# A change to a kernel

A Trainium2 kernel in raw Bass. Each change is traced through the code before it is run; then its result is given, and at the end why.

## The inputs

The reference program's inputs, by name, type and shape:

~~~text
L0_attn_x: float32 [8, 256, 256]
L0_attn_w_qkv: float32 [256, 768]
L0_attn_w_out: float32 [256, 256]
L0_attn_ln_scale: float32 [16]
L0_attn_ln_bias: float32 [16]
L0_ffn_gate_w: float32 [64, 256]
L0_ffn_experts_w1: float32 [64, 176, 256]
L0_ffn_experts_w2: float32 [64, 256, 176]
L0_ffn_shared_gate_up: float32 [704, 256]
L0_ffn_shared_down: float32 [256, 352]
L0_c: float32 [8, 256]
L0_wmod: float32 [256, 1536]
~~~

## The kernel

This version passes the check below. Parts that the changes do not touch are left out, as marked.

~~~python
from contextlib import ExitStack
import concourse.bass as bass
from concourse import mybir
ALU = mybir.AluOpType
ACT = mybir.ActivationFunctionType
F32 = mybir.dt.float32
F32R = mybir.dt.float32r
F16 = mybir.dt.float16
I32 = mybir.dt.int32
U32 = mybir.dt.uint32
AX_X = mybir.AxisListType.X
P = 128
B, N, E = 8, 256, 256
TOK = B * N
TILES = TOK // P
EC = E // P
HEADS, D = 16, 16
QK = 2 * E // P
GROUP = 512
TURNS = TOK // GROUP
S_RING, A_RING = 4, 3
UNITS = 16
TPG = GROUP // P
BPG = GROUP // N
NEXP, INNER, TOPK = 64, 176, 6
IC = 2
IP = INNER // IC
ROUTED_TILES = (TOK * TOPK + NEXP * (P - 1)) // P
RING = 4
SLOT_TILES = -(-ROUTED_TILES // RING) * RING
SHARED = 352
SH_CHUNKS = [(0, 128), (128, 128), (256, 96)]
EPS = 1e-5
CST = {}
# ... lines 35 to 39 left out
NCST = _at
HST = {}
_at = 0
for _name, _n in (("before", P), ("ones", P), ("exp_before", NEXP), ("exp_upto", NEXP),
                  ("tiles", SLOT_TILES), ("slots", P)):
    HST[_name] = (_at, _at + _n)
    _at += _n
NHST = _at
def build(nc, x, w_qkv, w_out, ln_cols, gate_t, w1_t, w2_t, gu_t, down_t, c_t, wmod, cst, hst, sel_d, out):
    with ExitStack() as ctx:
        def sb(name, shape, dt=F32):
            return ctx.enter_context(nc.sbuf_tensor(name, shape, dt))
        def sem(name):
            return ctx.enter_context(nc.semaphore(name))
        h2_dram = nc.dram_tensor("h2_rows", [TOK, E], F32, kind="Internal").ap()
        y_dram = nc.dram_tensor("expert_rows", [SLOT_TILES * P, E], F32, kind="Internal").ap()
        PS = ctx.enter_context(nc.psum_tensor("PS", [P, 8, 512], F32))
        cs = sb("cs", [P, NCST])
        hs = sb("hs", [P, NHST], F16)
        ln_col = sb("ln_col", [P, 2])
        wqkv_sb = sb("wqkv_sb", [P, EC, 3 * E])
        wout_sb = sb("wout_sb", [P, EC, E])
        gate_sb = sb("gate_sb", [P, EC, NEXP])
        mod_col = sb("mod_col", [P, 2, EC, B])
        mod_row = sb("mod_row", [P, B * 4 * E])
        x_all = sb("x_all", [P, TILES * E])
        h2T_all = sb("h2T_all", [P, EC, TOK])
        lg = sb("lg", [P, TILES * NEXP])
        mx = sb("mx", [P, TILES])
        zs = sb("zs", [P, TILES])
        p8 = sb("p8", [P, TILES, 8])
# ... lines 71 to 86 left out
        early_stack = ExitStack()
        def early(name, shape, dt=F32):
            return early_stack.enter_context(nc.sbuf_tensor(name, shape, dt))
        modulation_stack = ExitStack()
        def modulation(name, shape, dt=F32):
            return modulation_stack.enter_context(nc.sbuf_tensor(name, shape, dt))
        wmod_sb = modulation("wmod_sb", [P, EC, 6 * E])
        rows = modulation("rows", [B, 4, E])
        sel_sb = modulation("sel_sb", [B, B * P])
        cT = modulation("cT", [P, EC, B])
        silu_c = modulation("silu_c", [P, EC, B])
        rneg = modulation("rneg", [B, 2, E])
        rsgn = modulation("rsgn", [B, 2, E])
        modulation_stack.close()
        mod_now = early("mod_now", [P, 2, EC, BPG])
        st = early("st", [P, TPG, 6])
        mv = early("mv", [P, TPG, 2])
        sd = early("sd", [P, TPG])
        rstd = early("rstd", [P, TPG])
        xn = early("xn", [P, TPG, E])
        hT = early("hT", [P, EC, GROUP])
# ... lines 108 to 115 left out
        q_lo = early("q_lo", [P, 2, 2, GROUP], F32R)
        k_hi = early("k_hi", [P, 2, GROUP], F32R)
        k_lo = early("k_lo", [P, 2, GROUP], F32R)
        kk = early("kk", [P, 2, GROUP])
        v_sb = early("v_sb", [P, TPG, HEADS, D])
        va = early("va", [P, TPG, HEADS, 2, D + 1], F32R)
        s2 = early("s2", [P, S_RING, 2, 384])
        a_hi = early("a_hi", [P, A_RING, 2, 384], F32R)
        a_lo = early("a_lo", [P, A_RING, 2, 384], F32R)
        rows_av = early("rows_av", [2 * (D + 1), 2, 2, N])
        av = early("av", [P, 2 * 4, D + 1])
        rden = early("rden", [P, 2 * 4])
        o_sb = early("o_sb", [P, TPG, E])
        oT = early("oT", [P, 2, EC, P])
        gated = early("gated", [P, BPG, 2 * E])
        h2 = early("h2", [P, TPG, E])
        h2T = s2[:, 0:2, :, :].rearrange("p s r n -> p (s r n)")[:, 0:EC * GROUP].rearrange("p (c n) -> p c n", c=EC)
        early_stack.close()
        def late(name, shape, dt=F32):
            return ctx.enter_context(nc.sbuf_tensor(name, shape, dt))
        ex = late("ex", [P, TILES, NEXP])
        pr = late("pr", [P, TILES, NEXP + 2])
        rep = late("rep", [P, TILES, NEXP + 2])
        comb = late("comb", [P, TILES, NEXP])
        pos1 = late("pos1", [P, TILES, NEXP])
        mask = late("mask", [P, TILES, NEXP], F16)
        cum = late("cum", [P, TILES, NEXP], F16)
# ... lines 143 to 151 left out
        xgT = late("xgT", [P, 2, EC, P])
        w1b = late("w1b", [P, RING, EC, INNER])
        w2b = late("w2b", [IP, RING, IC, E])
        hx = late("hx", [IP, 2, IC, P])
        yb = late("yb", [P, RING, E])
        ki = late("ki", [P, 2, TOPK], U32)
        yg = late("yg", [P, 2, TOPK, E])
        acc = late("acc", [P, 2, E])
        def C(name, rows_=P):
            a, b = CST[name]
            return cs[0:rows_, a:b]
        def H(name, rows_=P):
            a, b = HST[name]
            return hs[0:rows_, a:b]
        ident = C("ident")
        s_wm = sem("modulation_weights_loaded")
# ... lines 168 to 170 left out
        s_x = sem("x_loaded")
        s_set = sem("buffers_set")
        s_silu = sem("silu_c_ready")
        s_modp = sem("mod_product")
        s_modc = sem("mod_columns")
        s_rowp = sem("rows_product")
        s_rows = sem("rows_ready")
        s_bc = sem("rows_broadcast")
        s_bce = sem("broadcast_copied")
        s_chain = sem("vector_steps")
        s_achain = sem("scalar_steps")
        s_turn = sem("vector_turn_steps")
        s_mv = sem("moments")
        s_sd = sem("deviation")
        s_xn = sem("normed")
# ... lines 186 to 221 left out
        s_h2d = sem("h2_stored")
        s_h2t = sem("h2_turned")
        s_h2T = sem("h2_turned_copied")
        s_h2k = sem("h2_turned_kept")
        s_lgp = sem("logits_product")
        s_lg = sem("logits_ready")
        s_ls = sem("logits_less_max")
# ... lines 229 to 262 left out
        s_wait = sem("waited")
        def then(eng, semaphore, value):
            eng.wait_ge(semaphore, value)
            eng.sem_inc(s_wait, 1)
        def project_out(pe, t, j):
            pe.wait_ge(s_oT, 4 * j + t + 1)
            for c in range(EC):
                last = nc.tensor.matmul(PS[:, 2 + t // 2, (t % 2) * E:(t % 2 + 1) * E], oT[:, t % 2, c, :],
                                        wout_sb[:, c, :], start=(c == 0), stop=(c == EC - 1))
            last.then_inc(s_ao, 1)
        def heads_norm(dve, j, idx, next_):
            v = nc.vector
            bb, f, par, _ = unit(2 * idx)
            dve.wait_ge(s_back, UNITS * j + 2 * idx + 2)
            if idx >= 1:
                dve.wait_ge(s_on, 8 * j + idx)
            o = PS[:, 6 + idx % 2, 0:2 * 4 * 2 * (D + 1)].rearrange("p (m a d) -> p m d a", a=2, d=D + 1)
            v.tensor_reduce(av[:, :, :], o, AX_X, ALU.add).then_inc(s_av4, 1)
            dve.wait_ge(s_av4, 8 * j + idx + 1)
            next_(v.reciprocal(rden[:, :], av[:, :, D]))
            dst = o_sb[:, 2 * bb:2 * bb + 2, f * P:(f + 1) * P].rearrange("p t (g a d) -> p t g a d", a=2, d=D)
            v.tensor_tensor(dst[:, :, :, par, :], av[:, :, 0:D].rearrange("p (t g) d -> p t g d", t=2),
                            rden[:, :].rearrange("p (t g) -> p t g", t=2).unsqueeze(3).broadcast_to([P, 2, 4, D]),
                            ALU.mult).then_inc(s_on, 1)
        def unit(n):
            return n // 8, n // 4 % 2, n // 2 % 2, n % 2
        N_W = 5
        block = ctx.enter_context(nc.Block())
        @block.sync
        def _(sp):
            sp.dma_start(cT[:, :, :], c_t.rearrange("(c p) b -> p c b", p=P)).then_inc(s_wm, 16)
            sp.dma_start(wmod_sb[:, :, :], wmod.rearrange("(c p) n -> p c n", p=P)).then_inc(s_wm, 16)
            sp.dma_start(sel_sb[:, :], sel_d).then_inc(s_wm, 16)
            sp.dma_start(cs[:, :], cst).then_inc(s_cst, 16)
            sp.dma_start(x_all[:, :].rearrange("p (t f) -> p t f", f=E),
                         x.rearrange("(t p) f -> p t f", p=P)).then_inc(s_x, 16)
            sp.dma_start(wqkv_sb[:, :, :], w_qkv.rearrange("(c p) n -> p c n", p=P)).then_inc(s_w, 16)
            sp.dma_start(ln_col[:, :], ln_cols).then_inc(s_w, 16)
            sp.dma_start(wout_sb[:, :, :], w_out.rearrange("(c p) n -> p c n", p=P)).then_inc(s_w, 16)
            sp.dma_start(gate_sb[:, :, :], gate_t.rearrange("(c p) n -> p c n", p=P)).then_inc(s_w, 16)
            sp.dma_start(hs[:, :], hst).then_inc(s_w, 16)
            with sp.Fori(0, TURNS) as j:
                then(sp, s_h2, 2 * j + 2)
                sp.dma_start(h2_dram[bass.ds(j * GROUP, GROUP), :].rearrange("(t p) f -> p t f", p=P),
                             h2[:, :, :]).then_inc(s_h2d, 16)
            sp.wait_ge(s_eo, 1)
            sp.wait_ge(s_h2d, 16 * TURNS + 16)
            sp.wait_ge(s_h2k, TURNS)
            sp.dma_start(gu_sb[:, :, :], gu_t.rearrange("(c p) n -> p c n", p=P)).then_inc(s_ws, 16)
            sp.dma_start(down_sb[:, 0:2, :], down_t[0:2 * P].rearrange("(c p) n -> p c n", p=P)).then_inc(s_ws, 16)
            sp.dma_start(down_sb[0:SHARED - 2 * P, 2, :], down_t[2 * P:SHARED]).then_inc(s_ws, 16)
            def load(tile, rnd, slot):
                e = sp.value_load(e_of[0:1, bass.ds(tile, 1)] if rnd is not None else e_of[0:1, tile:tile + 1],
                                  min_val=0, max_val=NEXP - 1)
                if rnd is not None:
                    then(sp, s_m1, tile - RING + 1)
                sp.dma_start(w1b[:, slot, :, :], w1_t[bass.ds(e, 1)].rearrange("a (c p) i -> p (a c) i", p=P))\
                    .then_inc(s_w1[slot], 16)
                if rnd is not None:
                    then(sp, s_m2, tile - RING + 1)
                sp.dma_start(w2b[:, slot, :, :], w2_t[bass.ds(e, 1)].rearrange("a (c p) h -> p (a c) h", p=IP))\
                    .then_inc(s_w2[slot], 16)
            for slot in range(RING):
                load(slot, None, slot)
            with sp.Fori(1, SLOT_TILES // RING) as r:
                for slot in range(RING):
                    load(r * RING + slot, r, slot)
            with sp.Fori(0, TILES // 2) as r:
                for b in range(2):
                    then(sp, s_final, 2 * r + b + 1)
                    sp.dma_start(out[bass.ds((2 * r + b) * P, P), :], acc[:, b, :]).then_inc(s_out[b], 16)
            for b in range(2):
                sp.wait_ge(s_out[b], 16 * (TILES // 2))
        @block.tensor
        def _(pe):
            mm = nc.tensor.matmul
            pe.wait_ge(s_silu, 1)
            pe.wait_ge(s_wm, 16 * 3)
            for kind in range(2):
                for c in range(EC):
                    at = (kind * EC + c) * B
                    for k in range(EC):
                        last = mm(PS[:, 0, at:at + B], wmod_sb[:, k, kind * E + c * P:kind * E + (c + 1) * P],
                                  silu_c[:, k, :], start=(k == 0), stop=(k == EC - 1))
            last.then_inc(s_modp, 1)
            for half in range(2):
                for k in range(EC):
                    last = mm(PS[0:B, 1 + half, :], silu_c[:, k, :],
                              wmod_sb[:, k, (2 + 2 * half) * E:(4 + 2 * half) * E], start=(k == 0), stop=(k == EC - 1))
            last.then_inc(s_rowp, 1)
            pe.wait_ge(s_rows, 1)
            pe.wait_ge(s_modc, 1)
            for b in range(B):
                for half in range(2):
                    n = 2 * b + half
                    if n >= 4:
                        pe.wait_ge(s_bce, n - 3)
                    mm(PS[:, 4 + n % 4, :], sel_sb[:, b * P:(b + 1) * P],
                       rows[:, 2 * half:2 * half + 2, :].rearrange("b k f -> b (k f)"),
                       start=True, stop=True).then_inc(s_bc, 1)
            pe.wait_ge(s_bce, 2 * B)
            pe.wait_ge(s_cst, 16)
            pe.wait_ge(s_w, 16 * N_W)
            with pe.Fori(0, TURNS) as j:
                for t in range(TPG):
                    pe.wait_ge(s_xn, TPG * j + t + 1)
                    for c in range(EC):
                        last = nc.tensor.transpose(PS[:, t // 2, c * N + t % 2 * P:c * N + (t % 2 + 1) * P], xn[:, t, c * P:(c + 1) * P], ident)
# ... lines 371 to 378 left out
                def values(t):
                    for k in range(EC):
                        last = mm(PS[:, t // 2, (t % 2) * E:(t % 2 + 1) * E], hT[:, k, t * P:(t + 1) * P],
                                  wqkv_sb[:, k, 2 * E:3 * E], start=(k == 0), stop=(k == EC - 1))
                    last.then_inc(s_v, 1)
                def centre(u):
                    pe.wait_ge(s_rope, 4 * j + u + 1)
                    if u >= 2:
                        pe.wait_ge(s_fin, 4 * j + u - 1)
                    mm(PS[:, 4 + u % 2, :], C("centre"), rc[:, u % 2, :], start=True, stop=False)
                    mm(PS[:, 4 + u % 2, :], C("centre_swap"), rs[:, u % 2, :], start=False, stop=True)\
                        .then_inc(s_cent, 1)
                def variance(u):
                    pe.wait_ge(s_sq, 4 * j + u + 1)
                    if u >= 2:
                        pe.wait_ge(s_qsd, 4 * j + u - 1)
                    mm(PS[:, 6 + u % 2, :], C("var"), sq[:, u % 2, :], start=True, stop=True).then_inc(s_var, 1)
                pe.wait_ge(s_hT, 4 * j + 4)
                proj(0)
                proj(1)
# ... lines 399 to 437 left out
                        def all_queries(a):
                            return bass.AP(a.tensor, a.offset, [list(a.ap[0]), [2 * P, 2], [1, P]])
# ... lines 440 to 507 left out
            def collect(n, b, first=False, final=False):
                pe.wait_ge(s_hot, n + 1)
                for k in range(TOPK):
                    last = mm(PS[:, 3, 0:SLOT_TILES], hot_s[:, b, k, :], hot_g[:, b, k, :],
                              start=(first and k == 0), stop=(final and k == TOPK - 1))
                last.then_inc(s_hotm, 1)
# ... lines 514 to 548 left out
            LOOPS = SLOT_TILES // RING - 1
            def step(g, q, r, **kw):
                turn(g + 1, q + (r + 1) // RING, (r + 1) % RING)
                inner(g, q + r // RING, r % RING)
                outer(g - 1, q + (r - 1) // RING, (r - 1) % RING, **kw)
# ... lines 554 to 562 left out
            pe.wait_ge(s_ws, 16 * 3)
            pe.wait_ge(s_h2k, TURNS)
            pe.wait_ge(s_yb, SLOT_TILES)
            def shared(j, first=False):
# ... lines 567 to 584 left out
            shared(0, first=True)
            with pe.Fori(1, TURNS) as j:
                shared(j)
        @block.scalar
        def _(act):
            a = nc.scalar.activation
            act.wait_ge(s_wm, 16 * 3)
            a(silu_c[:, :, :], cT[:, :, :], ACT.Silu).then_inc(s_silu, 1)
            for n in range(2 * B):
                act.wait_ge(s_bc, n + 1)
                a(mod_row[:, n * 2 * E:(n + 1) * 2 * E], PS[:, 4 + n % 4, :], ACT.Copy).then_inc(s_bce, 1)
            act.wait_ge(s_cst, 16)
            act.wait_ge(s_w, 16 * N_W)
            eps = C("eps")
            with act.Fori(0, TURNS) as j:
                act.wait_ge(s_mv, j + 1)
                a(sd[:, :], mv[:, :, 1], ACT.Sqrt, bias=eps).then_inc(s_sd, 1)
                act.wait_ge(s_now, j + 1)
                for bb in range(BPG):
                    act.wait_ge(s_xnT, 4 * j + 2 * bb + 2)
                    for c in range(EC):
                        a(hT[:, c, bb * N:(bb + 1) * N], PS[:, bb, c * N:(c + 1) * N], ACT.Identity,
                          bias=mod_now[:, 0, c, bb:bb + 1], scale=mod_now[:, 1, c, bb:bb + 1]).then_inc(s_hT, 1)
                def squares(u):
                    act.wait_ge(s_cent, 4 * j + u + 1)
                    if u >= 2:
                        act.wait_ge(s_var, 4 * j + u - 1)
                    a(sq[:, u % 2, :], PS[:, 4 + u % 2, :], ACT.Square).then_inc(s_sq, 1)
                def deviation(u):
                    act.wait_ge(s_var, 4 * j + u + 1)
                    if u >= 2:
                        act.wait_ge(s_fin, 4 * j + u - 1)
                    a(qsd[:, u % 2, :], PS[:, 6 + u % 2, :], ACT.Sqrt, bias=eps).then_inc(s_qsd, 1)
                def q_scale(u):
                    if u >= 1:
                        act.wait_ge(s_fin, 4 * j + u)
                    a(scaled[:, :], PS[:, 4 + u % 2, :], ACT.Identity, scale=ln_col[:, 0:1]).then_inc(s_scale, 1)
                def q_high(u):
                    act.wait_ge(s_fin, 4 * j + u + 1)
                    for par in range(2):
                        a(q_hi[:, par, u, :], q_sum[:, :], ACT.Identity, scale=C(("even", "odd")[par])).then_inc(s_qh, 1)
                def k_high(f):
                    act.wait_ge(s_kk, 2 * j + f + 1)
                    a(k_hi[:, f, :], kk[:, f, :], ACT.Identity).then_inc(s_kh, 1)
# ... lines 629 to 650 left out
                def high(n):
                    act.wait_ge(s_s4, UNITS * j + n + 1)
                    if n >= A_RING:
                        act.wait_ge(s_av, UNITS * j + n - A_RING + 1)
                    a(a_hi[:, n % A_RING, :, :], s2[:, n % S_RING, :, :], ACT.Identity).then_inc(s_hi, 1)
                def square(n):
                    act.wait_ge(s_sc, UNITS * j + n + 1)
                    if n >= S_RING:
                        act.wait_ge(s_lo, UNITS * j + n - S_RING + 1)
                    a(s2[:, n % S_RING, :, :], PS[:, 2 * (n % 2):2 * (n % 2) + 2, 0:384], ACT.Square).then_inc(s_s2, 1)
# ... lines 661 to 693 left out
            def store(tile, slot):
                act.wait_ge(s_yb, tile + 1)
                act.dma_start(y_dram[bass.ds(tile * P, P), :], yb[:, slot, :]).then_inc(s_yd[slot], 16)
            silu(0, 0, first=True)
            silu(1, 1, first=True)
# ... lines 699 to 722 left out
        def _(dve):
            v = nc.vector
            steps = [0]
            def link(ins):
                steps[0] += 1
                ins.then_inc(s_chain, 1)
                dve.wait_ge(s_chain, steps[0])
            dve.sem_inc(s_h2d, 16)
            dve.wait_ge(s_modp, 1)
            both = PS[:, 0, 0:2 * EC * B]
            v.tensor_copy(mod_col[:, 0, :, :].rearrange("p c b -> p (c b)"), both[:, 0:EC * B])
            v.tensor_scalar(mod_col[:, 1, :, :].rearrange("p c b -> p (c b)"), both[:, EC * B:2 * EC * B], 1.0, None,
                            ALU.add).then_inc(s_modc, 1)
            dve.wait_ge(s_rowp, 1)
            v.tensor_copy(rows[:, 0:2, :].rearrange("b k f -> b (k f)"), PS[0:B, 1, :])
            v.tensor_scalar(rows[:, 2, :], PS[0:B, 2, 0:E], 1.0, None, ALU.add)
            link(v.tensor_copy(rows[:, 3, :], PS[0:B, 2, E:2 * E]))
            gates = rows[:, 0:4:3, :]
            v.tensor_scalar(rneg[:, :, :], gates, -1.0, None, ALU.mult)
            link(v.tensor_scalar(rsgn[:, :, :], gates, 0.0, 2.0, ALU.is_ge, ALU.mult))
            link(v.tensor_tensor(rneg[:, :, :], gates, rneg[:, :, :], ALU.max))
            link(v.tensor_scalar(rneg[:, :, :], rneg[:, :, :], 0.25, None, ALU.max))
            link(v.tensor_scalar(rsgn[:, :, :], rsgn[:, :, :], -1.0, None, ALU.add))
            v.tensor_tensor(gates, rsgn[:, :, :], rneg[:, :, :], ALU.mult).then_inc(s_rows, 1)
            dve.wait_ge(s_x, 16)
            dve.wait_ge(s_cst, 16)
            dve.wait_ge(s_w, 16 * N_W)
            dve.wait_ge(s_modc, 1)
            dve.wait_ge(s_bce, 2 * B)
            v.memset(va[:, :, :, 0, D:D + 1].bitcast(F32).rearrange("p t h d -> p (t h) d"), 1.0)
            v.memset(va[:, :, :, 1, D:D + 1].bitcast(F32).rearrange("p t h d -> p (t h) d"), 0.0).then_inc(s_set, 1)
            PER = 24
            with dve.Fori(0, TURNS) as j:
                done = [0]
                def next_(ins):
                    done[0] += 1
                    ins.then_inc(s_turn, 1)
                    dve.wait_ge(s_turn, j * PER + done[0])
                def moments(ts):
                    for t in ts:
                        ins = v.bn_stats(st[:, t, :], x_all[:, bass.ds((TPG * j + t) * E, E)])
                    done[0] += 1
                    ins.then_inc(s_turn, 1)
                    then(dve, s_turn, j * PER + done[0])
                    for t in ts:
                        ins = v.bn_aggr(mv[:, t, :], st[:, t, :])
                    return ins
                moments(range(TPG)).then_inc(s_mv, 1)
                v.tensor_copy(mod_now[:, :, :, :].rearrange("p k c b -> p (k c) b"),
                              mod_col[:, :, :, :].rearrange("p k c b -> p (k c) b")[:, :, bass.ds(BPG * j, BPG)])\
# ... lines 773 to 775 left out
                for t in range(TPG):
                    v.tensor_scalar(xn[:, t, :], x_all[:, bass.ds((TPG * j + t) * E, E)], mv[:, t, 0:1],
                                    rstd[:, t:t + 1], ALU.subtract, ALU.mult).then_inc(s_xn, 1)
                cos = C("cos").unsqueeze(1).broadcast_to([P, BPG, N])
                sin = C("sin").unsqueeze(1).broadcast_to([P, BPG, N])
                def two(ap):
                    return ap.rearrange("p (b n) -> p b n", b=BPG)
                def rope(u):
# ... lines 784 to 786 left out
                    v.tensor_tensor(two(rc[:, u % 2, :]), two(PS[:, 2 + u % 2, :]), cos, ALU.mult)
                    v.tensor_tensor(two(rs[:, u % 2, :]), two(PS[:, 2 + u % 2, :]), sin, ALU.mult).then_inc(s_rope, 1)
                def q_shift(u):
                    dve.wait_ge(s_scale, 2 * j + u + 1)
# ... lines 791 to 793 left out
                    v.scalar_tensor_tensor(out=q_sum[:, :], in0=qsd[:, u % 2, :], scalar=ln_col[:, 1:2],
                                           in1=scaled[:, :], op0=ALU.mult, op1=ALU.add).then_inc(s_fin, 1)
                def q_low(u):
                    dve.wait_ge(s_qh, 4 * j + 2 * u + 2)
# ... lines 798 to 801 left out
                def k_norm(u):
                    dve.wait_ge(s_qsd, 4 * j + u + 1)
                    dve.wait_ge(s_fin, 4 * j + u)
                    next_(v.reciprocal(qrs[:, :], qsd[:, u % 2, :]))
                    v.tensor_tensor(kk[:, u - 2, :], PS[:, 4 + u % 2, :], qrs[:, :], ALU.mult).then_inc(s_fin, 1)
                rope(0)
                rope(1)
# ... lines 809 to 822 left out
                for n in range(UNITS):
                    dve.wait_ge(s_msk, UNITS * j + n + 1)
                    m = s2[:, n % S_RING, :, :].rearrange("p r n -> p (r n)")
                    v.tensor_tensor(m, m, m, ALU.mult).then_inc(s_s4, 1)
                    if n >= 1:
                        low(n - 1)
                    if n % 2 == 0 and n >= 6:
                        heads_norm(dve, j, n // 2 - 3, next_)
                low(UNITS - 1)
                for idx in range(UNITS // 2 - 3, UNITS // 2):
                    heads_norm(dve, j, idx, next_)
                for bb in range(BPG):
                    mrow = (BPG * j + bb) * 4 * E
                    def row(kind):
                        return mod_row[:, bass.ds(mrow + kind * E, E)].unsqueeze(1).broadcast_to([P, 2, E])
                    def tiles(ap):
                        return ap.rearrange("p (t f) -> p t f", t=2)
                    xs = tiles(x_all[:, bass.ds((TPG * j + 2 * bb) * E, 2 * E)])
                    dve.wait_ge(s_ao, 4 * j + 2 * bb + 2)
                    next_(v.tensor_tensor(tiles(gated[:, bb, :]), tiles(PS[:, 2 + bb, :]), row(0), ALU.mult))
                    v.tensor_tensor(xs, tiles(gated[:, bb, :]), xs, ALU.add).then_inc(s_turn, 1)
                    done[0] += 1
                    then(dve, s_turn, j * PER + done[0])
                    moments((2 * bb, 2 * bb + 1)).then_inc(s_mv2, 1)
                    dve.wait_ge(s_sd2, 2 * j + bb + 1)
                    next_(v.reciprocal(rstd[:, 2 * bb:2 * bb + 2], sd[:, 2 * bb:2 * bb + 2]))
                    if bb == 0:
# ... lines 850 to 853 left out
                    hh = h2[:, 2 * bb:2 * bb + 2, :]
                    ins.then_inc(s_turn, 1)
                    done[0] += 1
                    dve.wait_ge(s_turn, j * PER + done[0])
                    next_(v.tensor_tensor(hh, hh, row(2), ALU.mult))
                    v.tensor_tensor(hh, hh, row(1), ALU.add).then_inc(s_h2, 1)
                assert done[0] == PER, done[0]
            dve.wait_ge(s_lg, TURNS)
            v.memset(pr[:, :, NEXP:NEXP + 1], 8.0)
            v.memset(pr[:, :, NEXP + 1:NEXP + 2], 9.0)
            v.memset(cum[:, 0, :], 0.0)
            wide = [P, TILES, NEXP]
            lg3 = lg[:, :].rearrange("p (t e) -> p t e", t=TILES)
            link(v.tensor_reduce(mx[:, :], lg3, AX_X, ALU.max))
            v.tensor_tensor(ex[:, :, :], lg3, mx[:, :].unsqueeze(2).broadcast_to(wide), ALU.subtract).then_inc(s_ls, 1)
            dve.wait_ge(s_ex, 1)
            link(v.tensor_reduce(zs[:, :], ex[:, :, :], AX_X, ALU.add))
# ... lines 871 to 880 left out
            link(ins)
            v.tensor_scalar(mask[:, :, :], rep[:, :, 0:NEXP], -1.0, None, ALU.is_equal).then_inc(s_mask, 1)
            dve.wait_ge(s_mask, 1)
            for i in range(1, TILES):
                ins = v.tensor_tensor(cum[:, i, :], cum[:, i - 1, :], mask[:, i - 1, :], ALU.add)
                if i < TILES - 1:
                    link(ins)
            ins.then_inc(s_mask, 1)
            dve.wait_ge(s_n, 1)
            link(v.tensor_copy(n_col[:, :], PS[0:NEXP, 0, 0:1]))
# ... lines 891 to 896 left out
            link(v.tensor_copy(e_end[:, :], PS[0:NEXP, 3, 0:1]))
            v.tensor_scalar(e_cmp[:, :], H("tiles", NEXP), e_end[:, 0:1], None, ALU.is_ge).then_inc(s_ec, 1)
            dve.wait_ge(s_e, 1)
            link(v.tensor_scalar(e_row[:, :], PS[0:1, 4, 0:SLOT_TILES], float(NEXP - 1), None, ALU.min))
# ... lines 901 to 934 left out
            def copy_x(tile, slot, first=False):
                b = slot % 2
                dve.wait_ge(s_xt, tile + 1)
                if not first:
                    dve.wait_ge(s_m1, tile - 1)
                v.tensor_copy(xgT[:, b, :, :].rearrange("p c n -> p (c n)"), PS[:, b, 0:E]).then_inc(s_xT, 1)
            def copy_y(tile, rnd, slot, first=False):
                b = slot % 2
                dve.wait_ge(s_m2, tile + 1)
                if not first:
                    dve.wait_ge(s_yd[slot], 16 * rnd)
                v.tensor_copy(yb[:, slot, :], PS[:, 6 + b, 0:E]).then_inc(s_yb, 1)
            copy_x(0, 0, first=True)
# ... lines 948 to 963 left out
            link(v.tensor_tensor(comb[:, :, :], comb[:, :, :], mx[:, :].unsqueeze(2).broadcast_to(wide), ALU.mult))
            for k in range(TOPK):
                link(v.tensor_tensor(ex[:, :, :], pos1[:, :, :],
                                     slot8[:, :, k:k + 1].broadcast_to(wide), ALU.is_equal))
                link(v.tensor_tensor(ex[:, :, :], ex[:, :, :], comb[:, :, :], ALU.mult))
                link(v.tensor_reduce(wk[:, k, :], ex[:, :, :], AX_X, ALU.add))
            def combine(i, j, t, chain, first=False):
                b = t % 2
                rnd = 2 * j + t // 2
                dve.wait_ge(s_sp, i + 1)
                dve.wait_ge(s_yg[b], 16 * TOPK * (rnd + 1))
                if not first:
                    dve.wait_ge(s_out[b], 16 * rnd)
                for k in range(TOPK):
                    src = PS[:, 4 + t, 0:E] if k == 0 else acc[:, b, :]
                    ins = v.scalar_tensor_tensor(out=acc[:, b, :], in0=yg[:, b, k, :],
                                                 scalar=wk[:, k, bass.ds(i, 1)], in1=src,
                                                 op0=ALU.mult, op1=ALU.add)
                    if k < TOPK - 1:
                        chain(ins)
                ins.then_inc(s_acc, 1)
                dve.wait_ge(s_acc, i + 1)
                chain(v.tensor_tensor(acc[:, b, :], acc[:, b, :], mod_row[:, bass.ds((4 * rnd + 3) * E, E)],
                                      ALU.mult))
                v.tensor_tensor(acc[:, b, :], acc[:, b, :], x_all[:, bass.ds(i * E, E)], ALU.add)\
                    .then_inc(s_final, 1)
            def group(j, chain, first=False):
                for i, (c0, cn_) in enumerate(SH_CHUNKS):
                    n = 3 * j + i
                    dve.wait_ge(s_sg, n + 1)
                    if i == 0 and not first:
                        dve.wait_ge(s_sp, 4 * j)
                    v.tensor_tensor(sact[0:cn_, i, :], sg[0:cn_, i % 2, :], PS[0:cn_, 2 * (i % 2) + 1, :], ALU.mult)\
                        .then_inc(s_sa, 1)
                for t in range(TPG):
                    combine(4 * j + t, j, t, chain, first=first and t < 2)
# ... lines 1000 to 1002 left out
            with dve.Fori(1, TURNS) as j:
                count = [0]
                def linked(ins):
                    count[0] += 1
                    ins.then_inc(s_chain, 1)
                    dve.wait_ge(s_chain, j * per + before - per + count[0])
                group(j, linked)
                assert count[0] == per
        @block.gpsimd
        def _(pool):
            g = nc.gpsimd
            pool.wait_ge(s_set, 1)
            with pool.Fori(0, TURNS) as j:
                for i in range(2):
                    then(pool, s_vh, 2 * j + i + 1)
                    hd = "p t h d -> p (t h) d"
                    g.tensor_tensor(va[:, 2 * i:2 * i + 2, :, 1, 0:D].rearrange(hd),
                                    v_sb[:, 2 * i:2 * i + 2, :, :].rearrange(hd),
                                    va[:, 2 * i:2 * i + 2, :, 0, 0:D].bitcast(F32).rearrange(hd), ALU.subtract)\
                        .then_inc(s_va, 1)
                for f in range(2):
                    then(pool, s_fin, 4 * j + 2 + f + 1)
                    g.tensor_scalar(kk[:, f, :], kk[:, f, :], ln_col[:, 0:1], ln_col[:, 1:2], ALU.mult, ALU.add)\
                        .then_inc(s_kk, 1)
                    then(pool, s_kh, 2 * j + f + 1)
                    g.tensor_tensor(k_lo[:, f, :], kk[:, f, :], k_hi[:, f, :].bitcast(F32), ALU.subtract)\
                        .then_inc(s_kl, 1)
                for n in range(UNITS):
                    then(pool, s_s2, UNITS * j + n + 1)
                    m = s2[:, n % S_RING, :, 0:2 * P].rearrange("p r (a n) -> p r a n", a=2)
                    g.affine_select(out=m, in_=m, pattern=[[0, 2], [0, 2], [1, P]], compare_op=ALU.is_ge, fill=0.0,
                                    base=0, channel_multiplier=-1).then_inc(s_msk, 1)
                then(pool, s_h2T, j + 1)
                g.tensor_copy(h2T_all[:, :, bass.ds(j * GROUP, GROUP)], h2T[:, :, :]).then_inc(s_h2k, 1)
            pool.wait_ge(s_tok, 1)
            pool.wait_ge(s_h2d, 16 * TURNS + 16)
            def gather(index, slot):
                g.indirect_dma_start(out=xg[:, slot, :], out_offset=None, in_=h2_dram,
                                     in_offset=bass.IndirectOffsetOnAxis(ap=index, axis=0)).then_inc(s_xg[slot], 16)
            for slot in range(RING):
                gather(tok_of[:, slot:slot + 1], slot)
            with pool.Fori(1, SLOT_TILES // RING) as r:
                for slot in range(RING):
                    tile = RING * r + slot
                    then(pool, s_xt, tile - RING + 1)
                    g.tensor_copy(ti[:, slot:slot + 1], tok_of[:, bass.ds(tile, 1)]).then_inc(s_ti, 1)
                    then(pool, s_ti, tile - RING + 1)
                    gather(ti[:, slot:slot + 1], slot)
            pool.wait_ge(s_ystored, 1)
            pool.wait_ge(s_slots, 1)
            idx = slot_i[:, :].bitcast(U32)
            def choices(i, b):
                g.tensor_copy(ki[:, b, :], idx[:, bass.ds(8 * i, TOPK)]).then_inc(s_ki, 1)
                then(pool, s_ki, i + 1)
                for k in range(TOPK):
                    g.indirect_dma_start(out=yg[:, b, k, :], out_offset=None, in_=y_dram,
                                         in_offset=bass.IndirectOffsetOnAxis(ap=ki[:, b, k:k + 1], axis=0))\
                        .then_inc(s_yg[b], 16)
            choices(0, 0)
            choices(1, 1)
            with pool.Fori(1, TILES // 2) as r:
                for b in range(2):
                    then(pool, s_acc, 2 * r + b - 1)
                    choices(2 * r + b, b)
def constants():
    import numpy as np
    cst = np.zeros((P, NCST), np.float32)
    def put(name, a):
        lo, _ = CST[name]
        a = np.asarray(a, np.float32)
        cst[0:a.shape[0], lo:lo + a.shape[1]] = a
    head = np.arange(P) // D
    same = (head[:, None] == head[None, :]).astype(np.float32)
    centre = np.eye(P, dtype=np.float32) - same / np.float32(D)
    swap = np.arange(P) ^ (D // 2)
    put("ident", np.eye(P))
    put("centre", centre)
    put("centre_swap", centre[swap])
    put("var", same / np.float32(D))
    inv = (np.float32(1.0) / np.float32(10000.0) ** (np.arange(0, D, 2, dtype=np.float32) / np.float32(D))).astype(np.float32)
    ang = np.arange(N, dtype=np.float32)[None, :] * inv[:, None]
    half = np.arange(P) % (D // 2)
    first = (np.arange(P) % D < D // 2)[:, None]
    put("cos", np.cos(ang)[half])
    put("sin", np.where(first, np.sin(ang)[half], -np.sin(ang)[half]))
    put("even", (head % 2 == 0)[:, None])
    put("odd", (head % 2 == 1)[:, None])
    put("eps", np.full((P, 1), EPS))
    put("token", np.arange(P)[:, None] + P * np.arange(TILES)[None, :])
    put("steps", np.tile(P * np.arange(TOK // P)[None, :], (P, 1)))
    hst = np.zeros((P, NHST), np.float16)
    def put16(name, a):
        lo, _ = HST[name]
        a = np.asarray(a, np.float16)
        hst[0:a.shape[0], lo:lo + a.shape[1]] = a
    put16("before", np.triu(np.ones((P, P)), 1))
    put16("ones", np.ones((P, P)))
    put16("exp_before", np.triu(np.ones((NEXP, NEXP)), 1))
    put16("exp_upto", np.triu(np.ones((NEXP, NEXP)), 0))
    put16("tiles", np.tile(np.arange(SLOT_TILES)[None, :], (P, 1)))
    put16("slots", np.tile(np.arange(P)[None, :], (P, 1)))
    return cst, hst, np.repeat(np.eye(B, dtype=np.float32), P, axis=1)
def kernel(L0_attn_x, L0_attn_w_qkv, L0_attn_w_out, L0_attn_ln_scale, L0_attn_ln_bias, L0_ffn_gate_w,
           L0_ffn_experts_w1, L0_ffn_experts_w2, L0_ffn_shared_gate_up, L0_ffn_shared_down, L0_c, L0_wmod):
    import numpy as np
    import concourse.bacc as bacc
    from concourse.bass_utils import run_bass_kernel_spmd
    def lay(a):
        return np.ascontiguousarray(a)
    cst, hst, sel = constants()
    ln = np.stack([np.tile(np.asarray(L0_attn_ln_scale), P // D), np.tile(np.asarray(L0_attn_ln_bias), P // D)], axis=1)
    arrays = {
        "x": lay(L0_attn_x).reshape(TOK, E),
        "w_qkv": lay(L0_attn_w_qkv),
        "w_out": lay(L0_attn_w_out),
        "ln_cols": lay(ln),
        "gate_t": lay(np.asarray(L0_ffn_gate_w).T),
        "w1_t": lay(np.asarray(L0_ffn_experts_w1).transpose(0, 2, 1)),
        "w2_t": lay(np.asarray(L0_ffn_experts_w2).transpose(0, 2, 1)),
        "gu_t": lay(np.asarray(L0_ffn_shared_gate_up).T),
        "down_t": lay(np.asarray(L0_ffn_shared_down).T),
        "c_t": lay(np.asarray(L0_c).T),
        "wmod": lay(L0_wmod),
        "cst": cst,
        "hst": hst,
        "sel": sel,
    }
    nc = bacc.Bacc("TRN2", target_bir_lowering=False, num_devices=1)
    args = [nc.dram_tensor(name, a.shape, mybir.dt.from_np(a.dtype), kind="ExternalInput").ap()
            for name, a in arrays.items()]
    out = nc.dram_tensor("out", (TOK, E), F32, kind="ExternalOutput").ap()
    build(nc, *args, out)
    r = run_bass_kernel_spmd(nc, [arrays], core_ids=[0])
    return r.results[0]["out"].reshape(B, N, E)
~~~

## The check

Each version is built for the chip and then run in the instruction-level simulator with its race detector on. The run must end, and the outputs must be finite and agree with the reference within bounds. A version can fail by a data race, a semaphore race, a deadlock, NaN or inf, wrong values, a read of memory that it has not written, or a refusal by the build. The simulator fills memory that was never written with NaN and refuses most reads of bytes that still belong to an earlier tile.

## Change 1, to the kernel above

~~~diff
--- before.py
+++ after.py
@@ -45,12 +45,13 @@
     HST[_name] = (_at, _at + _n)
     _at += _n
 NHST = _at
-def build(nc, x, w_qkv, w_out, ln_cols, gate_t, w1_t, w2_t, gu_t, down_t, c_t, wmod, cst, hst, sel_d, out):
+def build(nc, x, w_qkv, w_out, ln_cols, gate_t, w1_t, w2_t, gu_t, down_t, c_t, wmod, cst, hst, out):
     with ExitStack() as ctx:
         def sb(name, shape, dt=F32):
             return ctx.enter_context(nc.sbuf_tensor(name, shape, dt))
         def sem(name):
             return ctx.enter_context(nc.semaphore(name))
+        rows_dram = nc.dram_tensor("modulation_rows", [B, 4 * E], F32, kind="Internal").ap()
         h2_dram = nc.dram_tensor("h2_rows", [TOK, E], F32, kind="Internal").ap()
         y_dram = nc.dram_tensor("expert_rows", [SLOT_TILES * P, E], F32, kind="Internal").ap()
         PS = ctx.enter_context(nc.psum_tensor("PS", [P, 8, 512], F32))
@@ -61,7 +62,6 @@
         wout_sb = sb("wout_sb", [P, EC, E])
         gate_sb = sb("gate_sb", [P, EC, NEXP])
         mod_col = sb("mod_col", [P, 2, EC, B])
-        mod_row = sb("mod_row", [P, B * 4 * E])
         x_all = sb("x_all", [P, TILES * E])
         h2T_all = sb("h2T_all", [P, EC, TOK])
         lg = sb("lg", [P, TILES * NEXP])
@@ -90,14 +90,17 @@
         modulation_stack = ExitStack()
         def modulation(name, shape, dt=F32):
             return modulation_stack.enter_context(nc.sbuf_tensor(name, shape, dt))
+        rows = modulation("rows", [B, 4, E])
+        gate_size = modulation("gate_size", [B, 2, E])
+        gate_sign = modulation("gate_sign", [B, 2, E])
         wmod_sb = modulation("wmod_sb", [P, EC, 6 * E])
-        rows = modulation("rows", [B, 4, E])
-        sel_sb = modulation("sel_sb", [B, B * P])
-        cT = modulation("cT", [P, EC, B])
-        silu_c = modulation("silu_c", [P, EC, B])
-        rneg = modulation("rneg", [B, 2, E])
-        rsgn = modulation("rsgn", [B, 2, E])
         modulation_stack.close()
+        h2 = early("h2", [P, TPG, E])
+        gated = early("gated", [P, BPG, 2 * E])
+        s2 = early("s2", [P, S_RING, 2, 384])
+        cT = early("cT", [P, EC, B])
+        silu_c = early("silu_c", [P, EC, B])
+        mod_row = early("mod_row", [P, BPG, 4 * E])
         mod_now = early("mod_now", [P, 2, EC, BPG])
         st = early("st", [P, TPG, 6])
         mv = early("mv", [P, TPG, 2])
@@ -119,7 +122,6 @@
         kk = early("kk", [P, 2, GROUP])
         v_sb = early("v_sb", [P, TPG, HEADS, D])
         va = early("va", [P, TPG, HEADS, 2, D + 1], F32R)
-        s2 = early("s2", [P, S_RING, 2, 384])
         a_hi = early("a_hi", [P, A_RING, 2, 384], F32R)
         a_lo = early("a_lo", [P, A_RING, 2, 384], F32R)
         rows_av = early("rows_av", [2 * (D + 1), 2, 2, N])
@@ -127,8 +129,6 @@
         rden = early("rden", [P, 2 * 4])
         o_sb = early("o_sb", [P, TPG, E])
         oT = early("oT", [P, 2, EC, P])
-        gated = early("gated", [P, BPG, 2 * E])
-        h2 = early("h2", [P, TPG, E])
         h2T = s2[:, 0:2, :, :].rearrange("p s r n -> p (s r n)")[:, 0:EC * GROUP].rearrange("p (c n) -> p c n", c=EC)
         early_stack.close()
         def late(name, shape, dt=F32):
@@ -157,6 +157,7 @@
         ki = late("ki", [P, 2, TOPK], U32)
         yg = late("yg", [P, 2, TOPK, E])
         acc = late("acc", [P, 2, E])
+        gate_row = late("gate_row", [P, B, E])
         def C(name, rows_=P):
             a, b = CST[name]
             return cs[0:rows_, a:b]
@@ -174,9 +175,13 @@
         s_modp = sem("mod_product")
         s_modc = sem("mod_columns")
         s_rowp = sem("rows_product")
+        s_rowr = sem("rows_product_read")
         s_rows = sem("rows_ready")
+        s_rowd = sem("rows_stored_in_dram")
         s_bc = sem("rows_broadcast")
-        s_bce = sem("broadcast_copied")
+        s_gr = sem("gate_rows_broadcast")
+        s_xr = sem("rest_of_x_loaded")
+        s_pchain = sem("pool_steps")
         s_chain = sem("vector_steps")
         s_achain = sem("scalar_steps")
         s_turn = sem("vector_turn_steps")
@@ -292,16 +297,22 @@
         def _(sp):
             sp.dma_start(cT[:, :, :], c_t.rearrange("(c p) b -> p c b", p=P)).then_inc(s_wm, 16)
             sp.dma_start(wmod_sb[:, :, :], wmod.rearrange("(c p) n -> p c n", p=P)).then_inc(s_wm, 16)
-            sp.dma_start(sel_sb[:, :], sel_d).then_inc(s_wm, 16)
+            x_tiles = x_all[:, :].rearrange("p (t f) -> p t f", f=E)
+            sp.dma_start(x_tiles[:, 0:TPG, :], x[0:GROUP, :].rearrange("(t p) f -> p t f", p=P)).then_inc(s_x, 16)
             sp.dma_start(cs[:, :], cst).then_inc(s_cst, 16)
-            sp.dma_start(x_all[:, :].rearrange("p (t f) -> p t f", f=E),
-                         x.rearrange("(t p) f -> p t f", p=P)).then_inc(s_x, 16)
             sp.dma_start(wqkv_sb[:, :, :], w_qkv.rearrange("(c p) n -> p c n", p=P)).then_inc(s_w, 16)
             sp.dma_start(ln_col[:, :], ln_cols).then_inc(s_w, 16)
             sp.dma_start(wout_sb[:, :, :], w_out.rearrange("(c p) n -> p c n", p=P)).then_inc(s_w, 16)
             sp.dma_start(gate_sb[:, :, :], gate_t.rearrange("(c p) n -> p c n", p=P)).then_inc(s_w, 16)
             sp.dma_start(hs[:, :], hst).then_inc(s_w, 16)
+            sp.dma_start(x_tiles[:, TPG:TILES, :], x[GROUP:TOK, :].rearrange("(t p) f -> p t f", p=P)).then_inc(s_xr, 16)
+            sp.wait_ge(s_rows, 1)
+            sp.dma_start(rows_dram.rearrange("b (k f) -> b k f", k=4), rows[:, :, :]).then_inc(s_rowd, 16)
+            sp.wait_ge(s_rowd, 16)
             with sp.Fori(0, TURNS) as j:
+                sp.dma_start(mod_row[:, :, :].rearrange("p b f -> p (b f)"),
+                             rows_dram[bass.ds(BPG * j, BPG), :].rearrange("b f -> (b f)").unsqueeze(0)
+                             .broadcast_to([P, BPG * 4 * E])).then_inc(s_bc, 16)
                 then(sp, s_h2, 2 * j + 2)
                 sp.dma_start(h2_dram[bass.ds(j * GROUP, GROUP), :].rearrange("(t p) f -> p t f", p=P),
                              h2[:, :, :]).then_inc(s_h2d, 16)
@@ -311,6 +322,8 @@
             sp.dma_start(gu_sb[:, :, :], gu_t.rearrange("(c p) n -> p c n", p=P)).then_inc(s_ws, 16)
             sp.dma_start(down_sb[:, 0:2, :], down_t[0:2 * P].rearrange("(c p) n -> p c n", p=P)).then_inc(s_ws, 16)
             sp.dma_start(down_sb[0:SHARED - 2 * P, 2, :], down_t[2 * P:SHARED]).then_inc(s_ws, 16)
+            sp.dma_start(gate_row[:, :, :], rows_dram[:, 3 * E:4 * E].unsqueeze(0).broadcast_to([P, B, E]))\
+                .then_inc(s_gr, 16)
             def load(tile, rnd, slot):
                 e = sp.value_load(e_of[0:1, bass.ds(tile, 1)] if rnd is not None else e_of[0:1, tile:tile + 1],
                                   min_val=0, max_val=NEXP - 1)
@@ -337,7 +350,7 @@
         def _(pe):
             mm = nc.tensor.matmul
             pe.wait_ge(s_silu, 1)
-            pe.wait_ge(s_wm, 16 * 3)
+            pe.wait_ge(s_wm, 16 * 2)
             for kind in range(2):
                 for c in range(EC):
                     at = (kind * EC + c) * B
@@ -347,20 +360,10 @@
             last.then_inc(s_modp, 1)
             for half in range(2):
                 for k in range(EC):
-                    last = mm(PS[0:B, 1 + half, :], silu_c[:, k, :],
+                    last = mm(PS[0:B, 6 + half, :], silu_c[:, k, :],
                               wmod_sb[:, k, (2 + 2 * half) * E:(4 + 2 * half) * E], start=(k == 0), stop=(k == EC - 1))
             last.then_inc(s_rowp, 1)
-            pe.wait_ge(s_rows, 1)
             pe.wait_ge(s_modc, 1)
-            for b in range(B):
-                for half in range(2):
-                    n = 2 * b + half
-                    if n >= 4:
-                        pe.wait_ge(s_bce, n - 3)
-                    mm(PS[:, 4 + n % 4, :], sel_sb[:, b * P:(b + 1) * P],
-                       rows[:, 2 * half:2 * half + 2, :].rearrange("b k f -> b (k f)"),
-                       start=True, stop=True).then_inc(s_bc, 1)
-            pe.wait_ge(s_bce, 2 * B)
             pe.wait_ge(s_cst, 16)
             pe.wait_ge(s_w, 16 * N_W)
             with pe.Fori(0, TURNS) as j:
@@ -389,6 +392,8 @@
                     mm(PS[:, 4 + u % 2, :], C("centre_swap"), rs[:, u % 2, :], start=False, stop=True)\
                         .then_inc(s_cent, 1)
                 def variance(u):
+                    if u == 0:
+                        pe.wait_ge(s_rowr, 1)
                     pe.wait_ge(s_sq, 4 * j + u + 1)
                     if u >= 2:
                         pe.wait_ge(s_qsd, 4 * j + u - 1)
@@ -588,11 +593,10 @@
         @block.scalar
         def _(act):
             a = nc.scalar.activation
-            act.wait_ge(s_wm, 16 * 3)
+            act.wait_ge(s_wm, 16 * 2)
             a(silu_c[:, :, :], cT[:, :, :], ACT.Silu).then_inc(s_silu, 1)
-            for n in range(2 * B):
-                act.wait_ge(s_bc, n + 1)
-                a(mod_row[:, n * 2 * E:(n + 1) * 2 * E], PS[:, 4 + n % 4, :], ACT.Copy).then_inc(s_bce, 1)
+            act.wait_ge(s_rowp, 1)
+            a(rows[:, :, :].rearrange("b (i k) f -> b i (k f)", i=2), PS[0:B, 6:8, :], ACT.Copy).then_inc(s_rowr, 1)
             act.wait_ge(s_cst, 16)
             act.wait_ge(s_w, 16 * N_W)
             eps = C("eps")
@@ -733,22 +737,10 @@
             v.tensor_copy(mod_col[:, 0, :, :].rearrange("p c b -> p (c b)"), both[:, 0:EC * B])
             v.tensor_scalar(mod_col[:, 1, :, :].rearrange("p c b -> p (c b)"), both[:, EC * B:2 * EC * B], 1.0, None,
                             ALU.add).then_inc(s_modc, 1)
-            dve.wait_ge(s_rowp, 1)
-            v.tensor_copy(rows[:, 0:2, :].rearrange("b k f -> b (k f)"), PS[0:B, 1, :])
-            v.tensor_scalar(rows[:, 2, :], PS[0:B, 2, 0:E], 1.0, None, ALU.add)
-            link(v.tensor_copy(rows[:, 3, :], PS[0:B, 2, E:2 * E]))
-            gates = rows[:, 0:4:3, :]
-            v.tensor_scalar(rneg[:, :, :], gates, -1.0, None, ALU.mult)
-            link(v.tensor_scalar(rsgn[:, :, :], gates, 0.0, 2.0, ALU.is_ge, ALU.mult))
-            link(v.tensor_tensor(rneg[:, :, :], gates, rneg[:, :, :], ALU.max))
-            link(v.tensor_scalar(rneg[:, :, :], rneg[:, :, :], 0.25, None, ALU.max))
-            link(v.tensor_scalar(rsgn[:, :, :], rsgn[:, :, :], -1.0, None, ALU.add))
-            v.tensor_tensor(gates, rsgn[:, :, :], rneg[:, :, :], ALU.mult).then_inc(s_rows, 1)
             dve.wait_ge(s_x, 16)
             dve.wait_ge(s_cst, 16)
             dve.wait_ge(s_w, 16 * N_W)
             dve.wait_ge(s_modc, 1)
-            dve.wait_ge(s_bce, 2 * B)
             v.memset(va[:, :, :, 0, D:D + 1].bitcast(F32).rearrange("p t h d -> p (t h) d"), 1.0)
             v.memset(va[:, :, :, 1, D:D + 1].bitcast(F32).rearrange("p t h d -> p (t h) d"), 0.0).then_inc(s_set, 1)
             PER = 24
@@ -832,13 +824,14 @@
                 for idx in range(UNITS // 2 - 3, UNITS // 2):
                     heads_norm(dve, j, idx, next_)
                 for bb in range(BPG):
-                    mrow = (BPG * j + bb) * 4 * E
                     def row(kind):
-                        return mod_row[:, bass.ds(mrow + kind * E, E)].unsqueeze(1).broadcast_to([P, 2, E])
+                        return mod_row[:, bb, kind * E:(kind + 1) * E].unsqueeze(1).broadcast_to([P, 2, E])
                     def tiles(ap):
                         return ap.rearrange("p (t f) -> p t f", t=2)
                     xs = tiles(x_all[:, bass.ds((TPG * j + 2 * bb) * E, 2 * E)])
                     dve.wait_ge(s_ao, 4 * j + 2 * bb + 2)
+                    if bb == 0:
+                        dve.wait_ge(s_bc, 16 * j + 16)
                     next_(v.tensor_tensor(tiles(gated[:, bb, :]), tiles(PS[:, 2 + bb, :]), row(0), ALU.mult))
                     v.tensor_tensor(xs, tiles(gated[:, bb, :]), xs, ALU.add).then_inc(s_turn, 1)
                     done[0] += 1
@@ -857,8 +850,10 @@
                     dve.wait_ge(s_turn, j * PER + done[0])
                     next_(v.tensor_tensor(hh, hh, row(2), ALU.mult))
                     v.tensor_tensor(hh, hh, row(1), ALU.add).then_inc(s_h2, 1)
+                dve.wait_ge(s_xr, 16)
                 assert done[0] == PER, done[0]
             dve.wait_ge(s_lg, TURNS)
+            dve.wait_ge(s_h2k, TURNS)
             v.memset(pr[:, :, NEXP:NEXP + 1], 8.0)
             v.memset(pr[:, :, NEXP + 1:NEXP + 2], 9.0)
             v.memset(cum[:, 0, :], 0.0)
@@ -967,6 +962,8 @@
                                      slot8[:, :, k:k + 1].broadcast_to(wide), ALU.is_equal))
                 link(v.tensor_tensor(ex[:, :, :], ex[:, :, :], comb[:, :, :], ALU.mult))
                 link(v.tensor_reduce(wk[:, k, :], ex[:, :, :], AX_X, ALU.add))
+            dve.wait_ge(s_gr, 16)
+            gate_rows = gate_row[:, :, :].rearrange("p b f -> p (b f)")
             def combine(i, j, t, chain, first=False):
                 b = t % 2
                 rnd = 2 * j + t // 2
@@ -983,8 +980,7 @@
                         chain(ins)
                 ins.then_inc(s_acc, 1)
                 dve.wait_ge(s_acc, i + 1)
-                chain(v.tensor_tensor(acc[:, b, :], acc[:, b, :], mod_row[:, bass.ds((4 * rnd + 3) * E, E)],
-                                      ALU.mult))
+                chain(v.tensor_tensor(acc[:, b, :], acc[:, b, :], gate_rows[:, bass.ds(rnd * E, E)], ALU.mult))
                 v.tensor_tensor(acc[:, b, :], acc[:, b, :], x_all[:, bass.ds(i * E, E)], ALU.add)\
                     .then_inc(s_final, 1)
             def group(j, chain, first=False):
@@ -1011,6 +1007,19 @@
         @block.gpsimd
         def _(pool):
             g = nc.gpsimd
+            psteps = [0]
+            def plink(ins):
+                psteps[0] += 1
+                ins.then_inc(s_pchain, 1)
+                pool.wait_ge(s_pchain, psteps[0])
+            pool.wait_ge(s_rowr, 1)
+            gates = rows[:, 0:4:3, :]
+            g.tensor_scalar(rows[:, 2, :], rows[:, 2, :], 1.0, None, ALU.add)
+            plink(g.tensor_scalar(gate_sign[:, :, :], gates, 0.0, 2.0, ALU.is_ge, ALU.mult))
+            plink(g.tensor_scalar(gate_sign[:, :, :], gate_sign[:, :, :], -1.0, None, ALU.add))
+            plink(g.tensor_tensor(gate_size[:, :, :], gates, gate_sign[:, :, :], ALU.mult))
+            plink(g.tensor_scalar(gate_size[:, :, :], gate_size[:, :, :], 0.25, None, ALU.max))
+            g.tensor_tensor(gates, gate_sign[:, :, :], gate_size[:, :, :], ALU.mult).then_inc(s_rows, 1)
             pool.wait_ge(s_set, 1)
             with pool.Fori(0, TURNS) as j:
                 for i in range(2):
@@ -1101,7 +1110,7 @@
     put16("exp_upto", np.triu(np.ones((NEXP, NEXP)), 0))
     put16("tiles", np.tile(np.arange(SLOT_TILES)[None, :], (P, 1)))
     put16("slots", np.tile(np.arange(P)[None, :], (P, 1)))
-    return cst, hst, np.repeat(np.eye(B, dtype=np.float32), P, axis=1)
+    return cst, hst
 def kernel(L0_attn_x, L0_attn_w_qkv, L0_attn_w_out, L0_attn_ln_scale, L0_attn_ln_bias, L0_ffn_gate_w,
            L0_ffn_experts_w1, L0_ffn_experts_w2, L0_ffn_shared_gate_up, L0_ffn_shared_down, L0_c, L0_wmod):
     import numpy as np
@@ -1109,7 +1118,7 @@
     from concourse.bass_utils import run_bass_kernel_spmd
     def lay(a):
         return np.ascontiguousarray(a)
-    cst, hst, sel = constants()
+    cst, hst = constants()
     ln = np.stack([np.tile(np.asarray(L0_attn_ln_scale), P // D), np.tile(np.asarray(L0_attn_ln_bias), P // D)], axis=1)
     arrays = {
         "x": lay(L0_attn_x).reshape(TOK, E),
@@ -1125,7 +1134,6 @@
         "wmod": lay(L0_wmod),
         "cst": cst,
         "hst": hst,
-        "sel": sel,
     }
     nc = bacc.Bacc("TRN2", target_bir_lowering=False, num_devices=1)
     args = [nc.dram_tensor(name, a.shape, mybir.dt.from_np(a.dtype), kind="ExternalInput").ap()
~~~

### Trace

1. The hunks, in order.
- `sel_d` leaves the arguments; `rows_dram` is added in DRAM.
- The persistent `mod_row` goes. `rows`, `gate_size`, `gate_sign` and `wmod_sb` form the modulation region.
- `h2`, `gated`, `s2`, `cT`, `silu_c` and a two-batch `mod_row` open the early region; the old places of `s2`, `gated` and `h2` go.
- `gate_row` is appended to the late region. New semaphores are `s_rowr`, `s_rowd`, `s_gr`, `s_xr` and `s_pchain`; `s_bce` goes.
- SP splits the x load, stores `rows`, loads `mod_row` each turn and loads `gate_row`.
- PE: `s_wm` is 32, the row products move to banks 6 and 7, the broadcast matmuls go, and `variance(0)` waits on `s_rowr`.
- ACT copies banks 6:8 into `rows`.
- DVE loses the gate arithmetic, indexes the new rows, and waits on `s_bc`, `s_xr`, `s_h2k` and `s_gr`.
- Pool gets the gate arithmetic. Host code drops `sel`.

2. Addresses, relative to the base of the early region, per partition. Modulation: `rows` 4*256*4 = 4096, at 0..4096; `gate_size` 2048, to 6144; `gate_sign` 2048, to 8192; `wmod_sb` 2*1536*4 = 12288, to 20480. Early: `h2` 4*256*4 = 4096, at 0..4096; `gated` 4096, to 8192; `s2` 4*2*384*4 = 12288, to 20480; `cT` and `silu_c` 64 each, to 20608; `mod_row` 8192, to 28800. So `h2` lies on `rows`, `gated` on the gate scratch, `s2` on `wmod_sb`. `cT`, `silu_c` and `mod_row` lie clear of the modulation region.

3. Can `s2` be written while PE still reads `wmod_sb`? ACT's `square(0)` comes after its own `act.wait_ge(s_rowp, 1)`, set by the last matmul that reads `wmod_sb`. Matmuls complete in program order. Pool and DVE touch `s2` only after `s_s2` or `s_msk`. Closed by the `s_rowp` wait.

4. Can `h2` or `gated` be written over live `rows` or scratch in turn 0? DVE waits `s_bc >= 16` at `bb == 0`. SP issues that load after `s_rowd >= 16`, whose store follows `s_rows >= 1`, set by Pool's last gate operation. The store of `rows` has landed and the scratch is dead by then. The printed `gated` write comes behind this wait, and `hh` is formed later still.

5. Gate arithmetic. For g = -0.1: sign is 0*2-1 = -1, size is max(0.1, 0.25) = 0.25, result -0.25. The old code gives -0.25. For g = 0.5 both give 0.5. Operands are SBUF fp32 on partitions 0..7, all served by Q7 core 0, and dependent steps are linked with `s_pchain` 1 to 4. The unlinked add on `rows[:, 2, :]` touches bytes no later Pool step touches, and four completed successors on the strict-FIFO queue stand before `s_rows`. Pool reads no PSUM.

6. ACT copy shapes: `PS[0:B, 6:8, :]` is [8,2,512]; the output view is [8,2,(2*256)]. Kinds 0,1 come from bank 6 and 2,3 from bank 7, as the products wrote them. `variance(0)` is the printed first reuse of bank 6 and waits `s_rowr`; bank 7 follows it. Bank 0 is protected by `s_modc`.

7. `mod_row` turnover. Turn 0: load, `s_bc` 16. Turn 1: SP first passes `s_h2 >= 2`, whose second increment is on the DVE add reading `row(1)` for `bb = 1`, after the linked uses of rows 0 and 2. Then `s_bc` 32 against `16*j+16` = 32. Turn 3: 64 against 64. One load is in flight at a time, so no early completion from another can fill the count.

8. x split: turn 0 reads tiles 0..3, under `s_x >= 16`. Tiles 4..15 are first read in turn 1, after `s_xr >= 16` at the end of turn 0. `s_wm` totals 32 against waits of 32. The removed `s_bce` waits guarded only the broadcast and the old `mod_row`.

9. The late region begins where the early one began, since `early_stack.close()` precedes it. `ex` is 16*64*4 = 4096, at 0..4096, exactly the bytes of `h2`. `pr` is 16*66*4 = 4224, at 4096..8320, on `gated` and the first 128 bytes of `s2`. `rep`, `comb` and `pos1` continue over `s2`.

10. `pr` over `s2`: `h2T` is a view of `s2`, read by Pool's copy and by PE for logits. DVE waits `s_h2k >= 4` for Pool's last copy and `s_lg >= 4` for the logits. `gated` is used by DVE alone in the printed code. These close.

11. `ex` over `h2`: who still reads `h2`? In turn 3 (j = 3), SP passes `then(sp, s_h2, 2 * j + 2)` = 8 and issues the store from `h2` to `h2_dram` with `.then_inc(s_h2d, 16)`. Its completion brings `s_h2d` to 16 + 4*16 = 80, counting `dve.sem_inc(s_h2d, 16)`. Which engine waits for 80? SP before `gu_sb`, and Pool before the gathers. Not DVE in the printed lines between the loop and `ex`.

12. Does another wait imply it? DVE's path to `v.tensor_tensor(ex[:, :, :], lg3, ...)` is: `s_lg >= 4`, `s_h2k >= 4`, three memsets, the linked `mx` reduction, then the write. `s_h2k` comes from Pool's copy after `s_h2T`, the turned h2 path; Pool's wait for `s_h2d` stands after that copy. `s_lg` stands for the logits product. Neither printed chain passes through SP's store. In the loop a DVE wait on `s_h2d` may sit in the omitted lines 850 to 853, but turn 3's store is issued only after turn 3's final h2 add, so no wait executed before that add can cover it.

13. Was this present before? `h2` was then last in the early region, behind xn, hT, q/k, `s2` and the rest, and `ex` at offset 0 lay on `mod_now`, `st`, `xn` and their neighbours. Moving `h2` to the front creates the overlap. The Trainium skill states that only the full increment of 16 means completion. So a DMA read of `h2` and a DVE write of `ex` share 4096 bytes per partition with nothing ordering them.

14. `gate_row`: SP loads it after `s_eo`, `s_h2d` and `s_h2k`, and from `rows_dram` after `s_rowd`. DVE reads it after `s_gr >= 16`, at offset `rnd*E` with rnd 0..7. It fits [8,256]. Persistent space falls by 32768 bytes, so the 8192 added is small.

15. Weighing: steps 3 to 8, 10 and 14 close. The open fault is step 11: the last `h2` store against the first `ex` write. On a quick DMA the bytes could be right, but the ordering is absent on every schedule and a race detector should report it. A data race is the forecast.

Verdict before the run: it fails with a data race (chance of passing: 10 in 100).

### Result

The version failed with a data race.

~~~text
RaceCondition: Single-core race (core 0)
WRITE(ex) without proper synchronization with prior op READ(h2) that updates h2_stored to 80, but this WRITE only waited on h2_stored >= 64. The prior op is SDMA packets on HWDGE queue of SP (qSPDynamicHW) engines 0,1,2,3,4,5,6,7,8,9,10,11,12,13,14,15 (#18 on engine 0).
Prior Instruction I-87 :  SP DMACopy out=[dt.float32@h2_rows_set:R[SP_tmp_85][[256, 128], [32768, 4], [1, 256]], R64[SP_bcreg1_lo:SP_bcreg1_hi]] in=[dt.float32@h2_set:[[1024, 128], [256, 4], [1, 256]], R64[SP_bcreg1_lo:SP_bcreg1_hi]] queue=qSPDynamicHW mode=Copy oob_is_err=True cce_op=AluOpType.bypass single_packet=False ant_dge_precooked=True  update:S[h2_stored]+=16
Current Instruction I-2084 : DVE TensorTensor wait:S[vector_steps]>=1 out=[dt.float32@ex_set:[[1024, 128], [1, 1024]]] in=[dt.float32@lg_set:[[1024, 128], [1, 1024]], dt.float32@mx_set:[[16, 128], [1, 16], [0, 64]]] op=AluOpType.subtract  update:S[logits_less_max]++1
~~~

## Trying a fix

Step 11 found this: READ(h2) is SP's turn-3 store, which updates `h2_stored` to 80, and WRITE(ex) is DVE's subtraction. DVE's 64 covers the opening 16 and three stores. A repair can give DVE the 80; waiting before the late writes keeps the new layout.

~~~diff
--- before.py
+++ after.py
@@ -855,4 +855,5 @@
             dve.wait_ge(s_lg, TURNS)
             dve.wait_ge(s_h2k, TURNS)
+            dve.wait_ge(s_h2d, 16 * TURNS + 16)
             v.memset(pr[:, :, NEXP:NEXP + 1], 8.0)
             v.memset(pr[:, :, NEXP + 1:NEXP + 2], 9.0)
~~~

The threshold is 16 * 4 + 16 = 80, reached only when all four stores have landed, so `ex` follows the last read of `h2`. SP issues that store after `s_h2` reaches 8, which DVE has already given before the new wait, so no cycle arises. No space or step count changes. The remaining risk is a second overlap of late tiles with the moved early ones, or a wrong value behind the first fault, that the race hid. Chance of passing: 87 in 100.

The patched version passed the check.

The run confirms that DVE's wait for 80 removes the reported race and that no second fault shows in the check; it was not run on a chip. The patch cures the fault and keeps the new layout. It orders slightly more than the fault needs: the three memsets and the `mx` reduction touch no byte of `h2`, yet they now wait for the last store too. The wait could stand directly before the subtraction that writes `ex`.

## Why change 1 failed

The deciding rule is that an engine may rewrite a buffer that a DMA reads only where its write is ordered, directly or through another engine, behind that DMA's completion, as by a wait for its full completion count. That only the full count means completion comes from the Trainium skill's DMA page, and the message bears the rule out. Before the change `h2` closed the early region, and the first late tile lay on `mod_now`, `st`, `xn` and their neighbours. A chip is exposed too: a late store could send `ex` values to `h2_dram`, which the experts gather.

The trace in hindsight. The forecast was right, and by the true cause. Steps 11 and 12 decided it. The message settles the doubt in step 12 about the left-out lines: whatever wait on `s_h2d` they hold reaches one store short.

Step 3 leaves out a wait in "Pool and DVE touch `s2` only after `s_s2` or `s_msk`": `h2T` is a view of `s2`, and Pool reads it after `then(pool, s_h2T, j + 1)`, behind its waits on `s_s2`. The closing still looks sound, but the writer of `h2T` is left out. Step 10's logits reader, and the link from it to `s_lg`, also rest on left-out lines; the pass of the patched version, not the message, supports them.

To carry over. When a change reorders buffers in a region that a later set reuses, lay both sets out in bytes and, for each new overlap, find what puts every last use of the old buffer, by an engine or a DMA, before the first write of the new one. Where a DMA's read has no such order, direct or through another engine, a wait on the writing engine for that DMA's full count closes it, provided that the DMA does not itself depend on something the engine does later.
